# Moving the sorted groups two earlier, breaking the range checks into scheduled steps, and staging the three-part bf16 split of the node table A over four loop trips

A Trainium2 kernel in Tile, reviewed for correctness before it was run.

## The reference

~~~python
import numpy as np
import jax
import jax.numpy as jnp
def _softmax(x, axis=-1):
    return jax.nn.softmax(x, axis=axis)
def _gelu(x):
    return jax.nn.gelu(x, approximate=True)
def _silu(x):
    return jax.nn.silu(x)
def _sigmoid(x):
    return jax.nn.sigmoid(x)
def _layernorm(x, axis=-1, eps=1e-05):
    m = jnp.mean(x, axis=axis, keepdims=True)
    v = jnp.var(x, axis=axis, keepdims=True)
    return (x - m) / jnp.sqrt(v + eps)
def _scatter_add(tgt, idx, src, axis=0):
    return tgt.at[idx].add(src)
def _segment_sum(src, seg, n):
    return jax.ops.segment_sum(src, seg, n)
kernel_name = 'mk_gnn_resnorm_d1_gnn_r8_b32963'
def setup_inputs(seed: int=0):
    np.random.seed(seed)
    _w = jnp.asarray
    def _rec_inputs():
        import jax
        import jax.numpy as jnp
        _gk = jax.random.key(seed)
        x = -0.000202 + 1 * jax.random.normal(jax.random.fold_in(_gk, 1), (6250, 128), jnp.float32)
        src = jax.random.randint(jax.random.fold_in(_gk, 2), (100000,), 0, 6250, jnp.int32)
        dst = jax.random.randint(jax.random.fold_in(_gk, 3), (100000,), 0, 6250, jnp.int32)
        _o = jnp.argsort(dst, stable=True)
        src = src[_o]
        dst = dst[_o]
        edge_attr_4 = 0.000714719 + 1.00021 * jax.random.normal(jax.random.fold_in(_gk, 11), (100000, 4), jnp.float32)
        return (x, src, dst, edge_attr_4)
    x, src, dst, edge_attr_4 = _rec_inputs()
    def _L0_gnn_setup():
        import jax, jax.numpy as jnp
        import numpy as np
        N = 6250
        E = 100000
        H = 128
        ED = 4
        def layer_norm(x, g, b, eps=1e-05):
            mu = jnp.mean(x, axis=-1, keepdims=True)
            var = jnp.mean(jnp.square(x - mu), axis=-1, keepdims=True)
            return (x - mu) * jax.lax.rsqrt(var + eps) * g + b
        key = jax.random.key(seed)
        ks = jax.random.split(key, 12)
        def lin(k, fan_in, fan_out):
            bound = 1.0 / np.sqrt(fan_in)
            kw, kb = jax.random.split(k)
            W = jax.random.uniform(kw, (fan_in, fan_out), minval=-bound, maxval=bound, dtype=jnp.float32)
            b = jax.random.uniform(kb, (fan_out,), minval=-bound, maxval=bound, dtype=jnp.float32)
            return (W, b)
        node_features = jax.random.normal(ks[0], (N, H), dtype=jnp.float32)
        edge_index = jax.random.randint(ks[1], (2, E), 0, N, dtype=jnp.int32)
        edge_features = jax.random.normal(ks[2], (E, ED), dtype=jnp.float32)
        mW1, mb1 = lin(ks[3], 2 * H + ED, H)
        mW2, mb2 = lin(ks[4], H, H)
        uW1, ub1 = lin(ks[5], 2 * H, H)
        uW2, ub2 = lin(ks[6], H, H)
        ln_g = jnp.ones((H,), dtype=jnp.float32)
        ln_b = jnp.zeros((H,), dtype=jnp.float32)
        return {'node_features': node_features, 'edge_features': edge_features, 'mW1': mW1, 'mb1': mb1, 'mW2': mW2, 'mb2': mb2, 'uW1': uW1, 'ub1': ub1, 'uW2': uW2, 'ub2': ub2, 'ln_g': ln_g, 'ln_b': ln_b, 'edge_index': edge_index}
    _L0_gnn_all = _L0_gnn_setup()
    _L0_gnn_in = {k: v for k, v in _L0_gnn_all.items() if k in ('mW1', 'mb1', 'mW2', 'mb2', 'uW1', 'ub1', 'uW2', 'ub2', 'ln_g', 'ln_b')}
    del _L0_gnn_all
    return {'x': x, 'src': src, 'dst': dst, 'edge_attr_4': edge_attr_4, 'L0_gnn_mW1': _L0_gnn_in['mW1'], 'L0_gnn_mb1': _L0_gnn_in['mb1'], 'L0_gnn_mW2': _L0_gnn_in['mW2'], 'L0_gnn_mb2': _L0_gnn_in['mb2'], 'L0_gnn_uW1': _L0_gnn_in['uW1'], 'L0_gnn_ub1': _L0_gnn_in['ub1'], 'L0_gnn_uW2': _L0_gnn_in['uW2'], 'L0_gnn_ub2': _L0_gnn_in['ub2'], 'L0_gnn_ln_g': _L0_gnn_in['ln_g'], 'L0_gnn_ln_b': _L0_gnn_in['ln_b']}
def reference(x, src, dst, edge_attr_4, L0_gnn_mW1, L0_gnn_mb1, L0_gnn_mW2, L0_gnn_mb2, L0_gnn_uW1, L0_gnn_ub1, L0_gnn_uW2, L0_gnn_ub2, L0_gnn_ln_g, L0_gnn_ln_b):
    import jax
    import jax.numpy as jnp
    def _L0_gnn_ref(node_features, edge_features, mW1, mb1, mW2, mb2, uW1, ub1, uW2, ub2, ln_g, ln_b, edge_index):
        import jax, jax.numpy as jnp
        import numpy as np
        N = 6250
        E = 100000
        H = 128
        ED = 4
        def layer_norm(x, g, b, eps=1e-05):
            mu = jnp.mean(x, axis=-1, keepdims=True)
            var = jnp.mean(jnp.square(x - mu), axis=-1, keepdims=True)
            return (x - mu) * jax.lax.rsqrt(var + eps) * g + b
        src = edge_index[0]
        dst = edge_index[1]
        msg_in = jnp.concatenate([node_features[src], node_features[dst], edge_features], axis=1)
        h = jax.nn.silu(msg_in @ mW1 + mb1)
        messages = h @ mW2 + mb2
        aggregated = jax.ops.segment_sum(messages, dst, num_segments=N)
        upd_in = jnp.concatenate([node_features, aggregated], axis=1)
        u = jax.nn.silu(upd_in @ uW1 + ub1)
        updated = u @ uW2 + ub2
        return layer_norm(node_features + updated, ln_g, ln_b)
    edge_index = jnp.stack([src, dst])
    x = _layernorm(x + _L0_gnn_ref(x, edge_attr_4, L0_gnn_mW1, L0_gnn_mb1, L0_gnn_mW2, L0_gnn_mb2, L0_gnn_uW1, L0_gnn_ub1, L0_gnn_uW2, L0_gnn_ub2, L0_gnn_ln_g, L0_gnn_ln_b, edge_index), axis=-1)
    return x
~~~

## The kernel before

This version passed the check below.

Parts that the change does not touch are left out, as marked.

~~~python
from contextlib import ExitStack
from bisect import bisect_right
from math import ceil, floor, prod, sqrt
import concourse.bass as bass
import concourse.tile as tile
from concourse import mybir
from concourse.masks import make_identity
from concourse._compat import with_exitstack
F32 = mybir.dt.float32
I32 = mybir.dt.int32
F16 = mybir.dt.float16
BF16 = mybir.dt.bfloat16
AF = mybir.ActivationFunctionType
OP = mybir.AluOpType
AX = mybir.AxisListType
ENG = mybir.EngineType
PSUM = bass.MemoryType.PSUM
DRAM = bass.MemoryType.DRAM
P = 128
EPS = 1e-5
IN_RANGE = "indices of nodes, which the reference takes to be in range"
@with_exitstack
# ... lines 23 to 40 left out
):
    nc = tc.nc
    N, H = x.shape
    E, ED = edge_attr.shape
    assert H == P and mW1.shape[0] == 2 * H + ED
    NT = -(-N // P)
    NP = NT * P
    G = 8
    GE = G * P
    NG = -(-E // GE)
    assert NG <= P
    W = 80
    WS = 112
    NW = NP + W
    AW = 768
    K1 = W + ED
    RB = 14
    AHEAD = 4
    LEAD = 3
    PACE = 3.5
    NEAR = 2.5
    RAW = 5
    NM = 4
    NST = 3
    NC = 10
    EC = E // NC
    EQ = 80
    EJ = EC // EQ
    TI = -(-E // P)
    SQ = 112
    SK = NG * G // SQ
    assert NG % RB == 0 and EC * NC == E and EJ * EQ == EC and SQ * SK == NG * G
    BN = 4
    batches = [(BN * k, BN) for k in range(NT // BN - 1)]
    rest_t = NT - BN * len(batches)
    batches += [(NT - rest_t, rest_t - 2), (NT - 2, 2)]
    NB = len(batches)
    last = [G * k + G for k in range(NB - 2)] + [NG - 4, NG - 1]
    assert rest_t == 5 and last[NB - 3] == NG - 10
    Q0, QD, QN = 17, 5, 16
    by_sort = {Q0 + QD * q: q for q in range(QN)}
    listed = [g for g in range(NG) if g not in by_sort]
    R = QN * G
    SORTED = Q0 - 9
    S0 = 96
    HB = GE // 2
    SLACK = 400.0
    LISTS = 3
    assert R % 32 == 0 and W <= S0 and S0 + G * ED == P and listed[RAW] == RAW
    def turn_of(g):
        return listed.index(g)
    def stage_of(g):
        return next((j for j, l in enumerate(listed) if l >= g), len(listed))
    def x_stage(k):
        return stage_of(G * k - G - LEAD)
    def made_for(g):
        stage = stage_of(g - 4) - 1 if g in by_sort else turn_of(g) - LEAD
        return max(k for k in range(NB) if k < 2 or x_stage(k) + 2 < stage)
    def ahead(g, n):
        i = listed.index(g) + n
        return listed[i] if i < len(listed) else NG
    def window(b, half):
        def edge(node, sign):
            q = node * GE / N
            return q + sign * (sqrt(16 * max(q - q * q / GE, 0.0) + SLACK) + 1.5)
        lo = max(floor(edge(b * P, -1)), half * HB)
        hi = min(ceil(edge(min(b * P + P - 1, N - 1), 1)) + 1, half * HB + HB)
        return lo, hi
    consts = ctx.enter_context(tc.tile_pool(name="consts", bufs=1))
    dram = ctx.enter_context(tc.tile_pool(name="dram", bufs=1, space=DRAM))
    def groups(n, g):
        return [(i, min(g, n - i)) for i in range(0, n, g)]
    def tiles_of(g):
        return min(G, TI - g * G)
    def batch_of(g):
        return next(k for k in range(NB) if g <= last[k])
    def bcast(name, row):
        t = consts.tile([P, H], F32, name=name)
# ... lines 119 to 121 left out
    def counted(ins, to, share=1.0):
        work_at.append(work_at[-1] + share * max(P, prod(to.shape[1:])))
        product_at.append(ins)
    def matmul(to, *operands, share=1.0, **flags):
# ... lines 126 to 130 left out
    kept = edges.enter_context(tc.tile_pool(name="kept", bufs=1))
    gath = edges.enter_context(tc.tile_pool(name="gath", bufs=AHEAD + 2))
    work = edges.enter_context(tc.tile_pool(name="edge", bufs=2))
    node = edges.enter_context(tc.tile_pool(name="node", bufs=2))
    ps = edges.enter_context(tc.tile_pool(name="edge_ps", bufs=2, space=PSUM))
    ps1 = edges.enter_context(tc.tile_pool(name="one_ps", bufs=1, space=PSUM))
    start = ExitStack()
    first = start.enter_context(tc.tile_pool(name="first", bufs=1, side="right"))
    def wide():
        return ps.tile([P, G, P], F32, name="pre")
    def narrow():
        return ps1.tile([P, 2 * P], F32, name="pt")
    def bank():
        return ps1.tile([P, BN, P], F32, name="pn")
    src_l = first.tile([SQ, SK, P], I32, name="src_l")
# ... lines 146 to 148 left out
    w1 = consts.tile([P, 2, H], F32, name="w1")
    xs, xT = {}, {}
    def load_x(eng, k, pool, **kw):
        i0, n = batches[k]
        xs[k] = pool.tile([P, BN, H], F32, **kw)
        if i0 + n > nf:
            nc.vector.memset(xs[k][:, nf - i0, :], 0.0)
            eng.dma_start(xs[k][: N - nf * P, nf - i0, :], x[nf * P :])
        n = min(n, nf - i0)
        eng.dma_start(
            xs[k][:, :n, :], x[i0 * P : (i0 + n) * P].rearrange("(i p) c -> p i c", p=P)
        )
    def load_first(k):
        eng = nc.sync if k % 2 else nc.scalar
        if k < 2:
            load_x(eng, k, node, name="x", bufs=3)
        else:
            load_x(eng, k, first, name="xf", bufs=NX)
    load_first(0)
    load_first(1)
    nc.scalar.dma_start(w1, mW1[: 2 * H].rearrange("(s k) f -> k s f", k=P))
    NX = 8
    for k in range(2, 2 + NX):
        load_first(k)
    ident = consts.tile([P, P], F32, name="ident")
    make_identity(nc, ident)
    w_row_i = first.tile([P, W], I32, name="w_row_i")
    nc.gpsimd.iota(w_row_i, pattern=[[1, W]], base=0, channel_multiplier=0)
    p_row_i = first.tile([P, G], I32, name="p_row_i")
    nc.gpsimd.iota(p_row_i, pattern=[[P, G]], base=0, channel_multiplier=1)
    src_i = consts.tile([P, NG, G], I32, name="src_i")
    src_s = src_i.rearrange("c g i -> c (g i)")
    src_0 = first.tile([SQ, P], F32, name="src_0")
# ... lines 182 to 185 left out
    tab_a = dram.tile([NP, H], F32, name="tab_a")
    tab_b = dram.tile([NW, H], F32, name="tab_b")
    sd = dram.tile([4, QN * GE], F16, name="sd")
    ea_d = dram.tile([ED, NG * GE], F32, name="ea_d")
    rows, bases, near = {}, {}, {}
    paced, begun = [], {}
    def fetch(g):
        if g >= NG:
            return
        rows[g] = gath.tile([P, G, H], F32, name="ga")
        for i in range(tiles_of(g)):
            ins = nc.gpsimd.indirect_dma_start(
                out=rows[g][:, i, :],
                out_offset=None,
                in_=x if g < RAW else tab_a[:, :],
                in_offset=bass.IndirectOffsetOnAxis(ap=src_i[:, g, i : i + 1], axis=0),
            )
# ... lines 203 to 205 left out
    floor_i = first.tile([1, NG], I32, name="floor_i")
    ceil_i = first.tile([1, (NB + 1) * G], I32, name="ceil_i")
# ... lines 208 to 213 left out
    pos_i = first.tile([R, P], I32, name="pos_i")
# ... lines 215 to 218 left out
    dst_l = first.tile([P, GE], I32, name="dst_l")
    full, rest = divmod(E, GE)
    low = full // 32 * 32
    if rest:
        nc.vector.memset(dst_l[low:NG], N)
    nc.sync.dma_start(dst_l[:low], dst[: low * GE].rearrange("(p j) -> p j", j=GE))
    for k in range(low, full):
        nc.sync.dma_start(
            dst_l[k : k + 1], dst[k * GE : (k + 1) * GE].rearrange("(o j) -> o j", o=1)
# ... lines 228 to 233 left out
    w_row = ps1.tile([P, W], F32, name="w_row")
    A = kept.tile([P, NT, H], F32, name="A")
    nc.vector.tensor_copy(w_row, w_row_i)
    p_rows = consts.tile([P, G], F32, name="p_rows")
    nc.vector.tensor_copy(p_rows, p_row_i)
    p_col = p_rows[:, 0:1]
    p_less = consts.tile([P, G], F32, name="p_less")
    nc.vector.tensor_scalar(p_less, p_row_i, -1.0, None, op0=OP.mult)
    part_i = first.tile([P, 1], I32, name="part_i")
    nc.vector.tensor_scalar(part_i, p_row_i[:, 0:1], 2, None, op0=OP.logical_shift_right)
    part = consts.tile([P, 1], F32, name="part")
    nc.vector.tensor_scalar(part, part_i, -float(S0 // ED), None, op0=OP.add)
    ones = consts.tile([P, P], F32, name="ones")
    nc.vector.memset(ones, 1.0)
    eps = consts.tile([P, 1], F32, name="eps")
    nc.vector.memset(eps, EPS)
    zero = consts.tile([P, 1], F32, name="zero")
    nc.vector.memset(zero, 0.0)
    deg_s = []
    for k in range(3):
        deg_s.append(consts.tile([W, P], F32, name=f"deg_s{k}"))
        nc.vector.memset(deg_s[k], 0.0)
    def deg_at(g):
        s, i = divmod(g - 1, 4) if g else (-1, 0)
        return deg_s[(s + 1) % 3], 32 * i
    def deg_col(g):
        t, c = deg_at(g)
        return t[:, c : c + 1]
    rel = consts.tile([P, NG, G], F32, name="rel")
    base_p = consts.tile([P, NG], F32, name="base_p")
    base_i = consts.tile([1, NG], I32, name="base_i")
    off_i = consts.tile([1, NG], I32, name="off_i")
    bad_i = consts.tile([1, 1], I32, name="bad_i")
    rel_s = consts.tile([P, QN, G], F32, name="rel_s")
    apart = first.tile([R, 1], F32, name="apart")
    def to_row(col, n):
        pt = narrow()
        transpose(pt[0:1, :n], col, ident[:n, :n])
        return pt[0:1, :n]
    parts = {}
    def halves():
        return bank().rearrange("p i f -> p (i f)"), selected()
    def lists_1():
        base_c = first.tile([NG, 1], F32, name="base_c")
        nc.vector.tensor_copy(base_c, dst_l[:, 0:1])
        rel_n = first.tile([P, GE], F32, name="rel_n")[:NG]
        nc.vector.tensor_scalar(rel_n, dst_l, base_c, None, op0=OP.subtract)
        parts.update(base_c=base_c, rel_n=rel_n)
        nc.vector.memset(floor_i[:, 0:1], 0)
        nc.vector.memset(floor_i[:, last[NB - 2] + 1 :], batches[NB - 1][0] * P)
# ... lines 284 to 293 left out
    def lists_2():
        n = G // 2
        to = rel.rearrange("c g i -> c i g")
        for h, pt in enumerate(halves()):
            for i in range(n):
                at = (h * n + i) * P
                transpose(
                    pt[:, i * NG : (i + 1) * NG], parts["rel_n"][:, at : at + P], ident[:NG, :NG]
                )
            nc.vector.tensor_copy(
                to[:, h * n : h * n + n, :], pt[:, : n * NG].rearrange("c (i g) -> c i g", g=NG)
            )
        base_f = first.tile([1, NG], F32, name="base_f")
        nc.vector.tensor_copy(base_f, to_row(parts["base_c"], NG))
        parts["base_f"] = base_f
    def lists_3():
        base_f = parts["base_f"]
        p_b = narrow()
        matmul(p_b[:, :NG], ones[0:1, :], base_f, start=True, stop=True)
        nc.vector.tensor_scalar(base_p, p_b[:, :NG], p_col, None, op0=OP.add)
        off = first.tile([1, NG], F32, name="off")
        nc.vector.tensor_copy(off, floor_i)
        nc.vector.tensor_sub(off, base_f, off)
        nc.vector.tensor_scalar(off_i, off, 0.0, float(AW - W), op0=OP.max, op1=OP.min)
        lim = first.tile([1, NG], F32, name="lim")
        nc.vector.tensor_copy(lim, ceil_i[:, G // 2 : G // 2 + NG])
        nc.vector.tensor_tensor(base_i, base_f, lim, op=OP.min)
        parts.update(off=off, lim=lim)
    def rest_of_sources():
        src_n = first.tile([SQ, SK, P], F32, name="src_n")
# ... lines 324 to 327 left out
                transpose(pt[:, k * SQ : (k + 1) * SQ], src_n[:, k0 - 1 + k, :], ident[:SQ, :SQ])
            nc.vector.tensor_copy(src_s[:, k0 * SQ : (k0 + n) * SQ], pt[:, : n * SQ])
            k0 += n
    def checks(rel_n, base_f, off, lim, apart):
        far = first.tile([NG, 2], F32, name="far")
        nc.vector.tensor_reduce(far[:, 0:1], rel_n, AX.X, OP.max)
        nc.vector.tensor_reduce(far[:, 1:2], rel_n, AX.X, OP.min)
        mid = (W - 1) / 2
        nc.vector.tensor_scalar(far, far, -mid, None, op0=OP.add)
        nc.vector.tensor_mul(far, far, far)
        nc.vector.tensor_reduce(far[:, 0:1], far, AX.X, OP.max)
        worst = first.tile([1, 5], F32, name="worst")
        nc.vector.tensor_reduce(worst[:, 4:5], to_row(apart, R), AX.X, OP.max)
        nc.vector.tensor_scalar(worst[:, 4:5], worst[:, 4:5], -SLACK, None, op0=OP.add)
        nc.vector.tensor_reduce(worst[:, 0:1], to_row(far[:, 0:1], NG), AX.X, OP.max)
        nc.vector.tensor_scalar(worst[:, 0:1], worst[:, 0:1], -mid * mid, None, op0=OP.add)
        nc.vector.tensor_reduce(worst[:, 1:2], off, AX.X, OP.min)
        nc.vector.tensor_scalar(worst[:, 1:2], worst[:, 1:2], -1.0, None, op0=OP.mult)
        nc.vector.tensor_reduce(worst[:, 2:3], off, AX.X, OP.max)
        nc.vector.tensor_scalar(worst[:, 2:3], worst[:, 2:3], float(W - AW), None, op0=OP.add)
        nc.vector.tensor_sub(lim, base_f, lim)
        nc.vector.tensor_reduce(worst[:, 3:4], lim, AX.X, OP.max)
        nc.vector.tensor_reduce(worst[:, 0:1], worst, AX.X, OP.max)
        nc.vector.tensor_scalar(bad_i, worst[:, 0:1], 0.0, None, op0=OP.is_gt)
    turn = edges.enter_context(tc.tile_pool(name="turn", bufs=1))
    ea_l = {}
    def attributes(c):
        t = turn.tile([EQ, EJ * ED], F32, name="ea_l")
# ... lines 356 to 358 left out
    def attribute_rows(c):
        t = turn.tile([EQ, ED, EJ], F32, name="ea_t")
        nc.scalar.copy(t, ea_l.pop(c).rearrange("q (j d) -> q d j", d=ED))
        to = ea_d[:, c * EC : (c + 1) * EC]
        nc.scalar.dma_start(to.rearrange("d (q j) -> q d j", q=EQ), t)
    def destinations(g):
        near[g] = work.tile([P, GE], I32, name="near")[:W]
        n = min(GE, E - g * GE)
        if n < GE:
            nc.vector.memset(near[g][:, n:], N)
# ... lines 369 to 374 left out
    def turned_x(k, pt, pool, **kw):
# ... lines 376 to 378 left out
        xT[k] = pool.tile([P, BN * P], F32, **kw)
        nc.scalar.copy(xT[k][:, : n * P], pt[:, :n, :].rearrange("p i f -> p (i f)"))
    def product(k, part, pm):
        n = batches[k][1]
# ... lines 383 to 386 left out
    def make_b(k):
# ... lines 388 to 390 left out
        tb = node.tile([P, BN, H], F32, name="o")
# ... lines 392 to 398 left out
    def turned_first(k):
        pt = wide()
        if k < 2:
            turned_x(k, pt, node, name="xT", bufs=3)
        else:
            turned_x(k, pt, first, name="xT", bufs=2)
        return pt
# ... lines 406 to 423 left out
    for k in range(NM):
        mv.append(consts.tile([P, H], F32, name=f"mv{k}"))
# ... lines 426 to 428 left out
    def fill_ends():
        zeros = first.tile([W, H], F32, name="zeros")
        nc.vector.memset(zeros, 0.0)
        nc.sync.dma_start(tab_b[NP:NW], zeros)
        pad = first.tile([ED, NG * GE - E], F32, name="pad")
        nc.vector.memset(pad, 0.0)
        nc.sync.dma_start(ea_d[:, E:], pad)
    w2 = consts.tile([P, H], F32, name="w2")
    u1 = consts.tile([P, 2, H], F32, name="u1")
    u2 = consts.tile([P, H], F32, name="u2")
    mb2_row = consts.tile([1, H], F32, name="mb2_row")
    mb2_col = consts.tile([P, 1], F32, name="mb2_col")
    ub1_col = consts.tile([P, 1], F32, name="ub1_col")
    wc = consts.tile([P, H], F32, name="wc")
    bc_row = consts.tile([1, H], F32, name="bc_row")
    ub2_row = consts.tile([1, BN, H], F32, name="ub2_row")
# ... lines 445 to 457 left out
    def merged():
        pt = narrow()
        transpose(pt[:, :H], w2, ident)
        w2t = first.tile([P, H], F32, name="w2t")
        nc.scalar.copy(w2t, pt[:, :H])
        pw = narrow()
        matmul(pw[:, :H], w2t, u1[:, 1, :], start=True, stop=True)
        nc.scalar.copy(wc, pw[:, :H])
        pb = narrow()
        matmul(pb[0:1, :H], mb2_col, u1[:, 1, :], start=True, stop=True)
        nc.scalar.copy(bc_row, pb[0:1, :H])
    hbuf, stbuf = [], []
    for k in range(2):
        hbuf.append(kept.tile([P, G, H], F32, name=f"h{k}"))
    for k in range(NST):
        stbuf.append(consts.tile([P, GE], F32, name=f"st{k}"))
    ohbuf = []
    for k in range(NST + 1):
        ohbuf.append(kept.tile([P, G, WS], F32, name=f"oh{k}"))
# ... lines 477 to 503 left out
    def matrices(g):
# ... lines 505 to 507 left out
        nc.vector.tensor_scalar(
# ... lines 509 to 512 left out
            op0=OP.is_equal,
            op1=OP.add,
            accum_out=deg_col(g),
        )
# ... lines 517 to 523 left out
    def turned_rows(g):
# ... lines 525 to 528 left out
        xg[g] = first.tile([P, G, P], F32, name="xg", bufs=2)
        nc.scalar.copy(xg[g], px)
    def before_rows(g):
        if g >= NG:
# ... lines 533 to 575 left out
    def open_batch(k):
        acc[k] = node.tile([P, AW], F32, name="acc")
        deg[k] = node.tile([1, AW], F32, name="deg")
# ... lines 579 to 586 left out
    def count(g, pt):
        k = batch_of(g)
        waiting.append(g)
        if g % 4 == 0 or g in last:
# ... lines 591 to 594 left out
            waiting.clear()
    def add(g, pt):
        k = batch_of(g)
        to = acc[k][:, bass.ds(offs[g], W)]
# ... lines 599 to 603 left out
    var = consts.tile([P, 2 * BN, 2], F32, name="var")
    nc.vector.memset(var, 1.0)
    pu, uT, y_sb, z_sb = {}, {}, {}, {}
    def moments(to, v, n):
        for i in range(n):
            st = node.tile([P, 6], F32, name="bn")
            nc.vector.bn_stats(st, v[:, i, :])
            nc.vector.bn_aggr(to[:, i, :], st)
    def node_x(k):
        n = batches[k][1]
        pu[k] = (bank().rearrange("p i f -> p (i f)") if k < NB - 1 else selected())[:, : n * P]
        matmul(pu[k], u1[:, 0, :], xT.pop(k)[:, : n * P], start=True, stop=False)
    def node_u(k):
# ... lines 617 to 623 left out
        uT[k] = node.tile([P, BN, P], F32, name="uT", bufs=1)
        nc.scalar.activation(uT[k][:, :n].rearrange("p i f -> p (i f)"), p, AF.Silu, bias=ub1_col)
    def node_y(k):
# ... lines 627 to 632 left out
        y_sb[k] = node.tile([P, BN, H], F32, name="y", bufs=1)
# ... lines 634 to 637 left out
    def with_b(k):
        n = batches[k][1]
        z_sb[k] = node.tile([P, BN, H], F32, name="z")
# ... lines 641 to 643 left out
    def inverse(lo, hi, k=None):
        r = node.tile([P, 2, 2 * BN], F32, name="r")
# ... lines 646 to 667 left out
    def node_z(k, r):
        n = batches[k][1]
        y, z = y_sb.pop(k), z_sb[k]
        for i in range(n):
            nc.vector.scalar_tensor_tensor(
                z[:, i, :], y[:, i, :], r[:, 0, i : i + 1], z[:, i, :], op0=OP.mult, op1=OP.add
            )
        moments(var[:, BN:], z, n)
    def node_o(k, r):
        i0, n = batches[k]
        o = node.tile([P, BN, H], F32, name="o")
        scaled(o, z_sb.pop(k), r, BN, n)
        m = min(i0 + n, nf) - i0
        if m > 0:
            eng = nc.scalar if k < NB - 1 else nc.sync
            eng.dma_start(out[i0 * P : (i0 + m) * P].rearrange("(i p) f -> p i f", p=P), o[:, :m])
        if i0 + n > nf:
# ... lines 685 to 704 left out
    def turned_lists():
        picked = first.tile([P, QN, G], F32, name="picked")
        nc.vector.tensor_copy(picked, src_i[:, Q0 : Q0 + QN * QD : QD, :])
        pt = narrow()
        transpose(pt[:R, :P], picked.rearrange("c q i -> c (q i)"), ident)
        again = first.tile([P, QN, G], F32, name="picked")
        nc.vector.tensor_copy(again, rel[:, Q0 : Q0 + QN * QD : QD, :])
        transpose(pt[:R, P:], again.rearrange("c q i -> c (q i)"), ident)
        return pt
    def sort_steps():
        src_q = first.tile([R, P], I32, name="src_q")
        rel_i = first.tile([R, P], I32, name="rel_i")
        sign = first.tile([R, 5], F32, name="sign")
        keys = first.tile([R, 2, P], F32, name="keys")
        rel_q = first.tile([R, P], F32, name="rel_back")
        natural = first.tile([R, P], F32, name="natural")
        def cut(t, d, u, turn=False):
            v = t.rearrange("p (a x b) -> p a x b", x=2, b=1 << d)[:, :, u]
            return v[:, :, ::-1] if turn else v
        def make():
            pt = turned_lists()
# ... lines 726 to 728 left out
            bit = first.tile([R, 3], I32, name="bit")
            for k in range(3):
# ... lines 731 to 733 left out
                )
            nc.vector.tensor_scalar(sign[:, :3], bit, 2.0, -1.0, op0=OP.mult, op1=OP.add)
            nc.vector.tensor_tensor(sign[:, 3:], sign[:, 0:2], sign[:, 1:3], op=OP.mult)
            nc.vector.tensor_scalar(src_q, pt[:R, :P], float(GE), None, op0=OP.add)
            nc.vector.tensor_copy(rel_i, pt[:R, P:])
            nc.vector.scalar_tensor_tensor(
# ... lines 740 to 747 left out
        def stage(d, turn, last):
            of = keys[:, at[0]]
            at[0] = 1 - at[0]
            to = natural if last else keys[:, at[0]]
            for u, op in ((0, OP.min), (1, OP.max)):
                nc.vector.tensor_tensor(cut(to, d, u), cut(of, d, 0), cut(of, d, 1, turn), op=op)
        def signed(s):
            nc.vector.tensor_scalar(natural, natural, sign[:, s : s + 1], None, op0=OP.mult)
        def across(x, turn):
            other = rel_q
            nc.vector.stream_shuffle(other, natural, [p ^ x for p in range(32)])
            nc.vector.scalar_tensor_tensor(
                natural, other[:, ::-1] if turn else other, -1.0, natural, op0=OP.mult, op1=OP.max
            )
        def plain():
            nc.vector.tensor_scalar(keys[:, at[0]], natural, sign[:, 0:1], None, op0=OP.mult)
        todo = [make]
        for level in range(1, 11):
            if level > 7:
# ... lines 767 to 769 left out
                for x, turn, k in plan:
                    todo.append(lambda c=k if s is None else 3 + k: signed(c))
                    s = k
                    todo.append(lambda x=x, turn=turn: across(x, turn))
                todo.append(plain)
            top = min(level, 7) - 1
            for d in range(top, -1, -1):
                turn = level <= 7 and d == top and d > 0
                last = level >= 7 and d == 0
                todo.append(lambda d=d, turn=turn, last=last: stage(d, turn, last))
        def spread():
            k = natural.bitcast(I32)
            U = first.tile([R, 4, P], I32, name="fields")
# ... lines 783 to 786 left out
            V = first.tile([R, 4, P], F16, name="fields16")
            nc.vector.tensor_copy(V, U)
            nc.sync.dma_start(sd.rearrange("f (p c) -> p f c", c=P), V)
            nc.vector.tensor_copy(rel_q, U[:, 3])
        def turned_back():
            pt = narrow()
            transpose(pt[:, :R], rel_q, ident[:R, :R])
            nc.vector.tensor_copy(rel_s.rearrange("c q i -> c (q i)"), pt[:, :R])
        def distance():
            node_i = first.tile([R, P], I32, name="node_i")
# ... lines 797 to 800 left out
            nc.vector.tensor_scalar(
                q, node_i, -float(GE), GE / N, op0=OP.add, op1=OP.mult
            )
            d = natural
            nc.vector.scalar_tensor_tensor(
                d, pos_i, -1.0 / P, q, op0=OP.mult, op1=OP.add
            )
            nc.vector.tensor_mul(d, d, d)
            s = rel_i.bitcast(F32)
            nc.vector.tensor_scalar(s, q, 16.0 / GE, -16.0, op0=OP.mult, op1=OP.add)
            nc.vector.tensor_mul(s, s, q)
            nc.vector.tensor_add(d, d, s)
            nc.vector.tensor_reduce(apart, d, AX.X, OP.max)
        return todo + [spread, distance], turned_back
    sel = []
    def prepare():
        pool = edges.enter_context(tc.tile_pool(name="sel", bufs=1, side="right"))
        t = {
            "O": lambda: pool.tile([P, G // 2, HB], BF16, name="O", bufs=3),
            "sc": lambda: pool.tile([P, 2, GE], F16, name="sc"),
            "ar": lambda: pool.tile([P, GE], F16, name="ar"),
            "h": lambda: pool.tile([P, G, H], F32, name="h_s"),
            "hT": lambda: pool.tile([P, HB], F32, name="hT", bufs=2),
        }
        t["Oc"] = pool.tile([P, GE], F32, name="Oc")
        t["st"] = pool.tile([P, GE], F32, name="st_s")
        t["mv"] = pool.tile([P, H], F32, name="mv_s")
        t["at"] = pool.tile([P, P], F32, name="at_s")
# ... lines 829 to 831 left out
        t["low"] = pool.tile([P, NT, H], BF16, name="A_low")
        t["first"] = pool.tile([P, G + 1, 2, H], BF16, name="A_high")
        for i in range(G):
            nc.sync.dma_start(t["mv"][S0 + ED * i : S0 + ED * i + ED], mW1[2 * H :])
        sel.append(t)
    now = {}
    A_16 = A.rearrange("p i f -> p (i f)").bitcast(BF16).rearrange("p (i s f) -> p i s f", s=2, f=H)
    def parts_of(b):
        t = sel[0]
        upper = t["first"][:, b] if b < G + 1 else A_16[:, b - G - 1]
        return upper[:, 0], upper[:, 1], t["low"][:, b]
    def split(c):
        t = sel[0]
        b0 = c * G + min(c, 1)
        n = G + 1 if c == 0 else G
        upper = t["first"] if c == 0 else A_16[:, b0 - G - 1 :]
        a = A[:, b0 : b0 + n]
        nc.scalar.copy(upper[:, :n, 0], a)
        nc.vector.tensor_sub(a, a, upper[:, :n, 0])
        nc.scalar.copy(upper[:, :n, 1], a)
        nc.vector.tensor_sub(t["low"][:, b0 : b0 + n], a, upper[:, :n, 1])
    def load_sorted(g):
        t, q = sel[0], by_sort[g]
        cols = slice(q * GE, (q + 1) * GE)
        need_bases(g)
# ... lines 857 to 868 left out
    def sorted_matrices(g):
        t = sel[0]
        nc.vector.tensor_scalar(
            t["st"][:W],
# ... lines 873 to 875 left out
            op0=OP.is_equal,
            op1=OP.add,
            accum_out=deg_col(g),
        )
        nc.vector.tensor_scalar(t["Oc"], now["sc"][:, 1], p_col, None, op0=OP.is_equal)
    def picks(c):
        half, r0 = c // 2, c % 2 * (G // 2)
        O = sel[0]["O"]()
        key = now["sc"][:, 0, half * HB : (half + 1) * HB]
        for j in range(G // 2):
            r = r0 + j
            if j < 2:
                nc.vector.tensor_scalar(
                    O[:, j], key, p_rows[:, r : r + 1], None, op0=OP.is_equal
                )
            else:
                nc.scalar.activation(O[:, j], key, AF.Square, bias=p_less[:, r : r + 1])
        nc.scalar.activation(O[:, 2:], O[:, 2:], AF.Relu, bias=ones[:, 0:1], scale=-1.0)
        now[c] = O
    def selected():
        return ps1.tile([P, HB], F32, name="po")
    def attribute_part(half):
        t = sel[0]
        cols = slice(half * HB, (half + 1) * HB)
        px = bank().rearrange("p i f -> p (i f)")
# ... lines 901 to 905 left out
    def begin_half(half):
        t = sel[0]
        now["po"] = selected()
        matmul(
            now["po"], t["mv"], t["st"][:, half * HB : (half + 1) * HB], start=True, stop=False
        )
    def select(c):
        half, r0 = c // 2, c % 2 * (G // 2)
        O, po = now.pop(c), now["po"]
        todo = []
        for b in range(NT):
            if r0 <= b % G < r0 + G // 2:
                lo, hi = window(b, half)
                if lo < hi:
                    todo.append((b, lo - half * HB, hi - half * HB))
        for i, (b, lo, hi) in enumerate(todo):
            for a in parts_of(b):
                last_one = c % 2 == 1 and i == len(todo) - 1 and a.tensor is sel[0]["low"].tensor
                matmul(
                    po[:, lo:hi], a, O[:, b % G - r0, lo:hi],
                    start=False, stop=last_one, share=1 / 3,
                )
    def sorted_hidden(half):
        now["hT", half] = sel[0]["hT"]()
        nc.scalar.activation(now["hT", half], now.pop("po"), AF.Silu)
    def turned_hidden(g, half):
        if half == 0:
            h_s[g] = sel[0]["h"]()
        px = bank().rearrange("p i f -> p (i f)")
        hT = now.pop(("hT", half))
        for i in range(G // 2):
            transpose(px[:, i * P : (i + 1) * P], hT[:, i * P : (i + 1) * P], ident)
        nc.scalar.copy(
            h_s[g][:, half * G // 2 : (half + 1) * G // 2].rearrange("p i f -> p (i f)"), px
        )
# ... lines 941 to 956 left out
    def sorted_before(j):
        for k in by_sort:
            if stage_of(k) == j:
                add(k, sums(k))
        for k in by_sort:
            d = stage_of(k) - j
# ... lines 963 to 988 left out
    def tables():
# ... lines 990 to 996 left out
        for k in range(NB):
# ... lines 998 to 1006 left out
            if k == 6:
                attribute_rows(0)
            if k >= LISTS and k - LISTS < len(stages):
                stages[k - LISTS]()
            elif k >= LISTS:
                if not steps:
                    steps, turned_back = sort_steps()
                for step in steps[:3]:
                    step()
                steps = steps[3:]
        return steps, turned_back
    todo, turned_back = tables()
    tables_end = work_at[-1]
    open_batch(0)
# ... lines 1021 to 1028 left out
    for j, g in enumerate(listed):
# ... lines 1030 to 1033 left out
            merged()
        if g == SORTED:
            turned_back()
            checks(parts["rel_n"], parts["base_f"], parts["off"], parts["lim"], apart)
            start.close()
            prepare()
        if SORTED <= g < SORTED + 6:
            split(g - SORTED)
        for c in range(1, NC):
            at = stage_of(max(1, c * EC // GE - 9))
            if j == at:
                attributes(c)
# ... lines 1046 to 1052 left out
            turned_rows(g + 2)
        load(ahead(g, LEAD))
        matrices(ahead(g, 2))
        if g < SORTED:
            n = -(-len(todo) // (SORTED - g))
            for step in todo[:n]:
                step()
            todo = todo[n:]
        if g == last[NB - 2] + 1:
            node_y(NB - 2)
# ... lines 1063 to 1069 left out
            with_b(NB - 1)
            node_x(NB - 1)
        sorted_before(j)
        add(g, sums(g))
        sorted_behind(j)
        node_stage(j)
        if g == last[NB - 2]:
# ... lines 1077 to 1080 left out
    junk = node.tile([P, 1], F32, name="junk", bufs=1)
# ... lines 1082 to 1086 left out
    node_o(k, inverse(BN, BN + n))
    knots = [g for g in listed if g <= Q0 + 1 or g - 1 in by_sort or g > max(by_sort)]
    turns = [turn_of(g) for g in knots]
    for ins, g, i in paced:
        t = turn_of(g) + i / G
        t -= (PACE if g < NG - 2 else PACE - 1) + NEAR * max(0.0, 1 - (t - RAW - 1) / (2 * RAW))
        if g < RAW:
            until = tables_end * (G * g + i - 2) / (RAW * G - 2)
        else:
            k = bisect_right(turns, t) - 1
            share = (t - turns[k]) / (turns[k + 1] - turns[k])
            until = begun[knots[k]] + share * (begun[knots[k + 1]] - begun[knots[k]])
        tc.add_manual_dep(
# ... lines 1100 to 1106 left out
    def update(pool, acc, deg, x_sb, xT):
        with ExitStack() as nodes:
            keep = nodes.enter_context(tc.tile_pool(name=f"keep{pool}", bufs=1))
            work = nodes.enter_context(tc.tile_pool(name=f"node{pool}", bufs=2))
            ps = nodes.enter_context(tc.tile_pool(name=f"node_ps{pool}", bufs=2, space=PSUM))
            y = keep.tile([P, NT, H], F32, name="y")
            mv = keep.tile([P, NT, 2], F32, name="mv")
            BG = 4
            def moments(dst_mv, v):
                st = work.tile([P, 6], F32, name="st")
                nc.vector.bn_stats(st, v)
                nc.vector.bn_aggr(dst_mv, st)
            for i0, n in groups(NT, BG):
                cols = slice(i0 * P, (i0 + n) * P)
                ps_a = ps.tile([P, BG * P], F32, name="ps_a")
                nc.tensor.matmul(ps_a[:, : n * P], w2, acc[:, cols], start=True, stop=False)
                nc.tensor.matmul(ps_a[:, : n * P], mb2_row, deg[:, cols], start=False, stop=True)
                aT = work.tile([P, BG * P], F32, name="aT")
                nc.vector.tensor_copy(aT[:, : n * P], ps_a[:, : n * P])
                ps_u = ps.tile([P, BG * P], F32, name="ps_u")
# ... lines 1127 to 1130 left out
                uT = work.tile([P, BG, P], F32, name="uT")
# ... lines 1132 to 1134 left out
                ps_y = ps.tile([P, BG, H], F32, name="ps_y")
                for i in range(n):
                    nc.tensor.matmul(ps_y[:, i, :], uT[:, i, :], u2, start=True, stop=True)
                xu = work.tile([P, BG, H], F32, name="xu")
# ... lines 1139 to 1144 left out
            def inv_std(m, n):
                r = work.tile([P, 2, n], F32, name="r")
# ... lines 1147 to 1152 left out
            def store(tile_, i0, n):
                m = min(i0 + n, nf) - i0
                if m > 0:
                    nc.sync.dma_start(
# ... lines 1157 to 1161 left out
            BO = 7
            for i0, n in groups(NT, BO):
                cols = slice(i0, i0 + n)
                wide = lambda t: t[:, None, :].to_broadcast([P, n, H])
                xb = work.tile([P, BO, H], F32, name="xb")
                nc.gpsimd.tensor_add(xb[:, :n], x_sb[:, cols, :], wide(b_b))
                r = inv_std(mv[:, cols, :], n)
                z = work.tile([P, BO, H], F32, name="z")
# ... lines 1170 to 1179 left out
                mz = work.tile([P, BO, 2], F32, name="mz")
# ... lines 1181 to 1183 left out
                o = work.tile([P, BO, H], F32, name="o")
# ... lines 1185 to 1195 left out
    with tc.If(bad > 0):
        with tc.tile_pool(name="all", bufs=1) as whole:
            x_sb = whole.tile([P, NT, H], F32, name="x_sb")
# ... lines 1199 to 1202 left out
            acc_all = whole.tile([P, NW], F32, name="acc_all")
            deg_all = whole.tile([1, NW], F32, name="deg_all")
# ... lines 1205 to 1207 left out
            xT_all = whole.tile([P, NP], F32, name="xT_all")
            with tc.tile_pool(name="turned", bufs=2, space=PSUM) as turned:
                for i in range(NT):
                    pt = turned.tile([P, P], F32, name="pt")
# ... lines 1212 to 1214 left out
def general(tc, tab_a, tab_b, src_i, rel, base_p, ea_d, p_col, ident, mW1, acc, deg):
    nc = tc.nc
    NP, H = tab_a.shape
    _, NG, G = src_i.shape
    ED = ea_d.shape[0]
    GE = G * P
    WR = 144
    SPARE = NP
    NA = NP + P
    with ExitStack() as es:
        dram = es.enter_context(tc.tile_pool(name="g_dram", bufs=1, space=DRAM))
        keep = es.enter_context(tc.tile_pool(name="g_keep", bufs=1))
        ps = es.enter_context(tc.tile_pool(name="g_ps", bufs=1, space=PSUM))
        sums = dram.tile([NA, WR], F32, name="sums")
        zeros = keep.tile([P, WR], F32, name="zeros")
# ... lines 1230 to 1232 left out
        below = keep.tile([P, P], F32, name="below")
        col_i = keep.tile([P, P], I32, name="col_i")
        nc.gpsimd.iota(col_i, pattern=[[1, P]], base=0, channel_multiplier=-1)
        nc.vector.tensor_scalar(below, col_i, 0.0, None, op0=OP.is_lt)
        spare = keep.tile([P, 1], F32, name="spare")
        nc.vector.tensor_scalar(spare, p_col, float(SPARE), None, op0=OP.add)
        we = keep.tile([ED, H], F32, name="we")
        nc.sync.dma_start(we, mW1[2 * H :])
        dst_f = keep.tile([P, NG, G], F32, name="dst_f")
        base_b = keep.tile([P, NG], F32, name="base_b")
        nc.vector.tensor_scalar(base_b, base_p, p_col, None, op0=OP.subtract)
        nc.vector.tensor_tensor(
            dst_f, rel, base_b[:, :, None].to_broadcast([P, NG, G]), op=OP.add
        )
        h = keep.tile([P, G, WR], F32, name="h")
        nc.vector.memset(h[:, :, H:], 0.0)
        nc.vector.memset(h[:, :, H : H + 1], 1.0)
        with tc.For_i(0, NG, 1) as g:
            src_g = keep.tile([P, G], I32, name="src_g")
            nc.vector.tensor_copy(src_g, src_i[:, bass.ds(g, 1), :].rearrange("p g i -> p (g i)"))
            dst_g = keep.tile([P, G], F32, name="dst_g")
            nc.vector.tensor_copy(dst_g, dst_f[:, bass.ds(g, 1), :].rearrange("p g i -> p (g i)"))
            dst_gi = keep.tile([P, G], I32, name="dst_gi")
            nc.vector.tensor_copy(dst_gi, dst_g)
            ea_g = keep.tile([ED, GE], F32, name="ea_g")
            nc.sync.dma_start(ea_g, ea_d[:, bass.ds(g * GE, GE)])
            ga = keep.tile([P, G, H], F32, name="ga")
            gb = keep.tile([P, G, H], F32, name="gb")
# ... lines 1261 to 1268 left out
            pre = ps.tile([P, G, H], F32, name="pre")
# ... lines 1270 to 1273 left out
            s = keep.tile([P, G, H], F32, name="s")
# ... lines 1275 to 1277 left out
            for i in range(G):
                d = dst_g[:, i : i + 1]
                pd = ps.tile([P, P], F32, name="pd")
                nc.tensor.transpose(pd, d.to_broadcast([P, P]), ident)
                same = keep.tile([P, P], F32, name="same")
                nc.vector.tensor_tensor(same, pd, d.to_broadcast([P, P]), op=OP.is_equal)
                before = keep.tile([P, P], F32, name="before")
                nc.vector.tensor_mul(before, same, below)
                n_before = keep.tile([P, 1], F32, name="n_before")
                nc.vector.tensor_reduce(n_before, before, AX.X, OP.add)
                shift = keep.tile([P, 1], F32, name="shift")
# ... lines 1289 to 1292 left out
                row = keep.tile([P, 1], I32, name="row")
                nc.vector.tensor_add(row, shift, d)
                ph = ps.tile([P, WR], F32, name="ph")
                nc.tensor.matmul(ph, same, h[:, i, :], start=True, stop=True)
                hs = keep.tile([P, WR], F32, name="hs")
# ... lines 1298 to 1305 left out
        for i in range(NP // P):
            part = keep.tile([P, WR], F32, name="part")
            nc.sync.dma_start(part, sums[i * P : (i + 1) * P])
            p_s = ps.tile([P, P], F32, name="p_s")
            nc.tensor.transpose(p_s, part[:, :H], ident)
            nc.vector.tensor_copy(acc[:, i * P : (i + 1) * P], p_s)
            p_d = ps.tile([1, P], F32, name="p_d")
            nc.tensor.transpose(p_d, part[:, H : H + 1], ident)
            nc.vector.tensor_copy(deg[:, i * P : (i + 1) * P], p_d)
_INS = [
# ... lines 1316 to 1320 left out
_OUTS = [((6250, 128), "float32")]
def kernel(**inputs):
# ... lines 1323 to 1329 left out
    for name in _INS:
        a = _np.ascontiguousarray(inputs[name])
        arrays[f"in_{name}_dram"] = a
        args.append(nc.dram_tensor(f"in_{name}_dram", a.shape, _mybir.dt.from_np(a.dtype), kind="ExternalInput").ap())
    for i, (shape, dtype) in enumerate(_OUTS):
        dt = _mybir.dt.from_np(_np.dtype(dtype))
        args.append(nc.dram_tensor(f"out_{i}_dram", shape, dt, kind="ExternalOutput").ap())
# ... lines 1337 to 1342 left out
~~~

## The change

The sorted groups now begin at group 15 instead of 17, so preparation at group 8 has to finish in fewer trips. The end-of-sort checks become four small steps (`check_1` to `check_4`) that run with the other queued sort steps before group 8. The split of `A` into high, middle and low bf16 parts is cut into three phases placed at different points of a trip. It covers up to two pieces per trip, so ScalarE copies and VectorE subtractions overlap with other work instead of alternating.

~~~diff
--- before.py
+++ after.py
@@ -76,16 +76,17 @@
     batches += [(NT - rest_t, rest_t - 2), (NT - 2, 2)]
     NB = len(batches)
     last = [G * k + G for k in range(NB - 2)] + [NG - 4, NG - 1]
     assert rest_t == 5 and last[NB - 3] == NG - 10
-    Q0, QD, QN = 17, 5, 16
+    Q0, QD, QN = 15, 5, 16
     by_sort = {Q0 + QD * q: q for q in range(QN)}
     listed = [g for g in range(NG) if g not in by_sort]
     R = QN * G
-    SORTED = Q0 - 9
+    SORTED = Q0 - 7
     S0 = 96
     HB = GE // 2
     SLACK = 400.0
+    SPLIT = ((0, 1), (1, 3), (3, 5), (5, 6))
     LISTS = 3
     assert R % 32 == 0 and W <= S0 and S0 + G * ED == P and listed[RAW] == RAW
     def turn_of(g):
         return listed.index(g)
@@ -327,27 +328,33 @@
             for k in range(n):
                 transpose(pt[:, k * SQ : (k + 1) * SQ], src_n[:, k0 - 1 + k, :], ident[:SQ, :SQ])
             nc.vector.tensor_copy(src_s[:, k0 * SQ : (k0 + n) * SQ], pt[:, : n * SQ])
             k0 += n
-    def checks(rel_n, base_f, off, lim, apart):
-        far = first.tile([NG, 2], F32, name="far")
-        nc.vector.tensor_reduce(far[:, 0:1], rel_n, AX.X, OP.max)
-        nc.vector.tensor_reduce(far[:, 1:2], rel_n, AX.X, OP.min)
-        mid = (W - 1) / 2
+    mid = (W - 1) / 2
+    def check_1():
+        parts["far"] = first.tile([NG, 2], F32, name="far")
+        nc.vector.tensor_reduce(parts["far"][:, 0:1], parts["rel_n"], AX.X, OP.max)
+    def check_2():
+        far = parts["far"]
+        nc.vector.tensor_reduce(far[:, 1:2], parts["rel_n"], AX.X, OP.min)
         nc.vector.tensor_scalar(far, far, -mid, None, op0=OP.add)
         nc.vector.tensor_mul(far, far, far)
         nc.vector.tensor_reduce(far[:, 0:1], far, AX.X, OP.max)
-        worst = first.tile([1, 5], F32, name="worst")
-        nc.vector.tensor_reduce(worst[:, 4:5], to_row(apart, R), AX.X, OP.max)
-        nc.vector.tensor_scalar(worst[:, 4:5], worst[:, 4:5], -SLACK, None, op0=OP.add)
-        nc.vector.tensor_reduce(worst[:, 0:1], to_row(far[:, 0:1], NG), AX.X, OP.max)
-        nc.vector.tensor_scalar(worst[:, 0:1], worst[:, 0:1], -mid * mid, None, op0=OP.add)
+    def check_3():
+        off, lim = parts["off"], parts["lim"]
+        worst = parts["worst"] = first.tile([1, 5], F32, name="worst")
         nc.vector.tensor_reduce(worst[:, 1:2], off, AX.X, OP.min)
         nc.vector.tensor_scalar(worst[:, 1:2], worst[:, 1:2], -1.0, None, op0=OP.mult)
         nc.vector.tensor_reduce(worst[:, 2:3], off, AX.X, OP.max)
         nc.vector.tensor_scalar(worst[:, 2:3], worst[:, 2:3], float(W - AW), None, op0=OP.add)
-        nc.vector.tensor_sub(lim, base_f, lim)
+        nc.vector.tensor_sub(lim, parts["base_f"], lim)
         nc.vector.tensor_reduce(worst[:, 3:4], lim, AX.X, OP.max)
+    def check_4():
+        worst = parts["worst"]
+        nc.vector.tensor_reduce(worst[:, 4:5], to_row(apart, R), AX.X, OP.max)
+        nc.vector.tensor_scalar(worst[:, 4:5], worst[:, 4:5], -SLACK, None, op0=OP.add)
+        nc.vector.tensor_reduce(worst[:, 0:1], to_row(parts["far"][:, 0:1], NG), AX.X, OP.max)
+        nc.vector.tensor_scalar(worst[:, 0:1], worst[:, 0:1], -mid * mid, None, op0=OP.add)
         nc.vector.tensor_reduce(worst[:, 0:1], worst, AX.X, OP.max)
         nc.vector.tensor_scalar(bad_i, worst[:, 0:1], 0.0, None, op0=OP.is_gt)
     turn = edges.enter_context(tc.tile_pool(name="turn", bufs=1))
     ea_l = {}
@@ -810,9 +817,9 @@
             nc.vector.tensor_scalar(s, q, 16.0 / GE, -16.0, op0=OP.mult, op1=OP.add)
             nc.vector.tensor_mul(s, s, q)
             nc.vector.tensor_add(d, d, s)
             nc.vector.tensor_reduce(apart, d, AX.X, OP.max)
-        return todo + [spread, distance], turned_back
+        return todo + [spread, distance, check_1, check_2, check_3, check_4], turned_back
     sel = []
     def prepare():
         pool = edges.enter_context(tc.tile_pool(name="sel", bufs=1, side="right"))
         t = {
@@ -839,18 +846,23 @@
     def parts_of(b):
         t = sel[0]
         upper = t["first"][:, b] if b < G + 1 else A_16[:, b - G - 1]
         return upper[:, 0], upper[:, 1], t["low"][:, b]
-    def split(c):
-        t = sel[0]
+    def piece(c):
         b0 = c * G + min(c, 1)
-        n = G + 1 if c == 0 else G
-        upper = t["first"] if c == 0 else A_16[:, b0 - G - 1 :]
-        a = A[:, b0 : b0 + n]
-        nc.scalar.copy(upper[:, :n, 0], a)
-        nc.vector.tensor_sub(a, a, upper[:, :n, 0])
-        nc.scalar.copy(upper[:, :n, 1], a)
-        nc.vector.tensor_sub(t["low"][:, b0 : b0 + n], a, upper[:, :n, 1])
+        n = G if c else G + 1
+        upper = sel[0]["first"] if c == 0 else A_16[:, b0 - G - 1 : b0 - 1]
+        return A[:, b0 : b0 + n], upper, sel[0]["low"][:, b0 : b0 + n]
+    def split_high(c):
+        a, upper, _ = piece(c)
+        nc.scalar.copy(upper[:, :, 0], a)
+    def split_middle(c):
+        a, upper, _ = piece(c)
+        nc.vector.tensor_sub(a, a, upper[:, :, 0])
+        nc.scalar.copy(upper[:, :, 1], a)
+    def split_low(c):
+        a, upper, low = piece(c)
+        nc.vector.tensor_sub(low, a, upper[:, :, 1])
     def load_sorted(g):
         t, q = sel[0], by_sort[g]
         cols = slice(q * GE, (q + 1) * GE)
         need_bases(g)
@@ -1033,13 +1045,13 @@
         if g == 5:
             merged()
         if g == SORTED:
             turned_back()
-            checks(parts["rel_n"], parts["base_f"], parts["off"], parts["lim"], apart)
             start.close()
             prepare()
-        if SORTED <= g < SORTED + 6:
-            split(g - SORTED)
+        pieces = range(*SPLIT[g - SORTED]) if 0 <= g - SORTED < len(SPLIT) else ()
+        for c in pieces:
+            split_high(c)
         for c in range(1, NC):
             at = stage_of(max(1, c * EC // GE - 9))
             if j == at:
                 attributes(c)
@@ -1052,8 +1064,10 @@
         if g + 2 < RAW:
             turned_rows(g + 2)
         load(ahead(g, LEAD))
         matrices(ahead(g, 2))
+        for c in pieces:
+            split_middle(c)
         if g < SORTED:
             n = -(-len(todo) // (SORTED - g))
             for step in todo[:n]:
                 step()
@@ -1069,8 +1083,10 @@
         if g == NG - 1:
             with_b(NB - 1)
             node_x(NB - 1)
         sorted_before(j)
+        for c in pieces:
+            split_low(c)
         add(g, sums(g))
         sorted_behind(j)
         node_stage(j)
         if g == last[NB - 2]:
~~~

## The check

The check is the build for the chip, then a run in the instruction-level simulator with its race detector on. The run must end, and the outputs must be finite and agree with the reference within bounds. The ways it can end:

A. it passes
B. a data race: two accesses to the same memory (SBUF, PSUM or DRAM) that nothing orders, a PSUM bank conflict among them
C. a semaphore race: a wait that different increments can meet, or an increment or clear that is not ordered with a wait and can change what the wait sees
D. deadlock or hang: instructions wait on each other for ever, whether the build finds the cycle, the simulator stops, or the run times out
E. NaN or inf turns up in an output or on the way
F. wrong values: finite, but they differ from the reference by more than the check allows
G. a read of memory that was never written or still holds another tile's data, or an access out of bounds
H. the build refuses the kernel: no space, an operand or instruction that the hardware rules do not allow, or a check of the builder such as low-precision accumulation
I. the chip stops the program with an error

## The review, before the run

**Least trusted: the split of `A`, because its output reuses the storage of its input.** `A_16` is a bf16 view of `A`. Tile `i` of `A` (128 fp32) holds the high and middle parts of another block, 9 tiles further on. `piece(c)` gives these ranges:

- c=0: input `A[0:9]`, upper in the separate tile `first`.
- c=1: input `A[9:17]`, upper `A_16[0:8]`.
- c=2: input `A[17:25]`, upper `A_16[8:16]`.
- c=3: input `A[25:33]`, upper `A_16[16:24]`.
- c=4: input `A[33:41]`, upper `A_16[24:32]`.
- c=5: input `A[41:49]`, upper `A_16[32:40]`.

The upper part of piece c+1 lies on the input of piece c. The old `split(c)` finished all four instructions before the next piece began, so the reuse was safe. `SPLIT = ((0, 1), (1, 3), (3, 5), (5, 6))` now puts pieces 1 and 2 in trip g=9 and pieces 3 and 4 in trip g=10. The order there is high(1), high(2), middle(1), middle(2), low(1), low(2).

Trip 9 by hand:

1. high(2) writes `A_16[8:16, 0]`, the first 64 floats of `A[8]` to `A[15]`. Piece 1 still needs `A[9:17]`.
2. middle(1) runs `tensor_sub(a, a, upper[:, :, 0])` on `A[9:17]`. For tiles 9 to 15 and features below 64 it reads pairs of bf16 as fp32. It writes the fp32 difference back in place, which destroys high(2) for blocks 18 to 24.
3. middle(2) reads those bytes as bf16. Every even feature is now the low 16 bits of an fp32 difference, so its exponent field is arbitrary.
4. The copy in middle(2) overwrites the second half of `A[9]` to `A[15]` before low(1) reads it.

Tile orders these overlapping accesses in program order, as it did for the same overlaps in the old version. The damage is therefore deterministic and not a race.

**Finite or not.** The low 16 bits come from a bf16 entry with exponent near 0x7D, modified by the subtraction. If piece 1's high value lies two binades lower and its last mantissa bit is odd, the top exponent bit flips. 0x7D then becomes 0xFD, and 0x7F (|A| from 1 to 2) becomes 0xFF, which is Inf or NaN.

The entries of `A` have a standard deviation near 0.4, so about 1.3 % reach 1. Roughly 5e-4 of the 7·128·64 = 57344 words then get exponent 0xFF, which is tens of words per pair. `a - upper` carries Inf or NaN into the middle part, and Inf minus Inf into the low part.

In `select`, each part is the stationary operand against one-hot `O`. NaN times zero spoils that feature over the whole window, then Silu, the sums and the layer norm. Other words near 1e37 cancel in PSUM and erase the true preactivation. So values would be wrong even if none were non-finite. Pieces 3 and 4 repeat this in trip 10.

**Checked and found safe:**

- Cover: the pieces cover 9 + 5·8 = 49 tiles. Across trips the order is right: low(0) precedes high(1), low(2) precedes high(3), and low(4) precedes high(5).
- Constants: `SORTED` stays 8 and `R` stays 128. Groups 15 to 90 leave 94, 95 and 97 listed. `last` meets the sorted set at 40 and 80, as it did at 32 and 72 before.
- Checks: at g=7, `n` equals the rest of `todo`, so `check_4` runs before `start.close()`. `far` comes before its readers, and `apart` is written in `distance` before `check_4`.
- `turned_back` now comes after the checks. `rel_q` has no writer after `spread`.
- `check_4` takes the single `pt` bank in mid-trip through `to_row`. Its readers follow at once, so a slot cycle is unlikely, though some users of `pt` are in lines left out.
- low(5) now follows `sorted_before(11)`. Half 0 selects only blocks up to 27, so an early select of group 15 would not need low(5).

Chances: A 3 %, B 2 %, C 0 %, D 2 %, E 68 %, F 22 %, G 2 %, H 1 %, I 0 %.

Forecast: E.

## The result

The version produced NaN or inf.

~~~text
NonfiniteError: A_265 has 90 nan elements, 0.06866455078125%
~~~

## The repair

A later version passed the same check. Against the failing version:

~~~diff
--- before.py
+++ after.py
@@ -79,19 +79,19 @@
     assert rest_t == 5 and last[NB - 3] == NG - 10
     Q0, QD, QN = 15, 5, 16
     by_sort = {Q0 + QD * q: q for q in range(QN)}
     listed = [g for g in range(NG) if g not in by_sort]
     R = QN * G
     SORTED = Q0 - 7
     S0 = 96
     HB = GE // 2
     SLACK = 400.0
-    SPLIT = ((0, 1), (1, 3), (3, 5), (5, 6))
+    AC = NT // 4
     LISTS = 3
     assert R % 32 == 0 and W <= S0 and S0 + G * ED == P and listed[RAW] == RAW
     def turn_of(g):
         return listed.index(g)
     def stage_of(g):
         return next((j for j, l in enumerate(listed) if l >= g), len(listed))
     def x_stage(k):
         return stage_of(G * k - G - LEAD)
     def made_for(g):
@@ -831,32 +831,32 @@
         }
         t["Oc"] = pool.tile([P, GE], F32, name="Oc")
         t["st"] = pool.tile([P, GE], F32, name="st_s")
         t["mv"] = pool.tile([P, H], F32, name="mv_s")
         t["at"] = pool.tile([P, P], F32, name="at_s")
         nc.vector.memset(t["st"][S0 - 32 : S0], 0.0)
         nc.vector.memset(t["mv"][S0 - 32 : S0], 0.0)
         nc.vector.memset(t["at"][:, :S0], 0.0)
         t["low"] = pool.tile([P, NT, H], BF16, name="A_low")
-        t["first"] = pool.tile([P, G + 1, 2, H], BF16, name="A_high")
+        t["first"] = pool.tile([P, AC + 1, 2, H], BF16, name="A_high")
         for i in range(G):
             nc.sync.dma_start(t["mv"][S0 + ED * i : S0 + ED * i + ED], mW1[2 * H :])
         sel.append(t)
     now = {}
     A_16 = A.rearrange("p i f -> p (i f)").bitcast(BF16).rearrange("p (i s f) -> p i s f", s=2, f=H)
     def parts_of(b):
         t = sel[0]
-        upper = t["first"][:, b] if b < G + 1 else A_16[:, b - G - 1]
+        upper = t["first"][:, b] if b < AC + 1 else A_16[:, b - AC - 1]
         return upper[:, 0], upper[:, 1], t["low"][:, b]
     def piece(c):
-        b0 = c * G + min(c, 1)
-        n = G if c else G + 1
-        upper = sel[0]["first"] if c == 0 else A_16[:, b0 - G - 1 : b0 - 1]
+        b0 = c * AC + min(c, 1)
+        n = AC if c else AC + 1
+        upper = sel[0]["first"] if c == 0 else A_16[:, b0 - AC - 1 : b0 - 1]
         return A[:, b0 : b0 + n], upper, sel[0]["low"][:, b0 : b0 + n]
     def split_high(c):
         a, upper, _ = piece(c)
         nc.scalar.copy(upper[:, :, 0], a)
     def split_middle(c):
         a, upper, _ = piece(c)
         nc.vector.tensor_sub(a, a, upper[:, :, 0])
         nc.scalar.copy(upper[:, :, 1], a)
     def split_low(c):
@@ -1042,19 +1042,19 @@
         begun[g] = work_at[-1]
         if g == 2:
             weights()
         if g == 5:
             merged()
         if g == SORTED:
             turned_back()
             start.close()
             prepare()
-        pieces = range(*SPLIT[g - SORTED]) if 0 <= g - SORTED < len(SPLIT) else ()
+        pieces = [g - SORTED] if 0 <= g - SORTED < 4 else []
         for c in pieces:
             split_high(c)
         for c in range(1, NC):
             at = stage_of(max(1, c * EC // GE - 9))
             if j == at:
                 attributes(c)
             if j == at + 1:
                 attribute_rows(c)
         sorted_ahead(j)
~~~

## Which parts matter

Each of these was run through the same check:

- only the part of the repair at lines 1051 to 1051 (from `pieces = range(*SPLIT[g - SORTED]) if 0 <= g - SORTED < len(SPLIT) els`) of the failing version: read memory that it had not written, or went out of bounds ("RuntimeError: Attempt to read data for sbuf tensor A_low_1413 (id: 154) accessed memory that's potentially conflicting with /   - pos_i_155 (line 215, id: 26) /   - dst_l_259 (line 220, id: 32)")
- the repair without its part at lines 840 to 840 (from `t["first"] = pool.tile([P, G + 1, 2, H], BF16, name="A_high")`) of the failing version: was refused by the build ("AssertionError: tensor_copy free size mismatch: AP[0] has 1152 elements per partition, AP[1] has 1664 elements per partition /   line 1354, in kernel: kernel_body(tc, *args) /   line 1053, in kernel_body: split_high(c)")
- the repair without its part at lines 848 to 853 (from `upper = t["first"][:, b] if b < G + 1 else A_16[:, b - G - 1]`) of the failing version: was refused by the build ("AssertionError: tensor_copy free size mismatch: AP[0] has 1664 elements per partition, AP[1] has 1152 elements per partition /   line 1354, in kernel: kernel_body(tc, *args) /   line 1053, in kernel_body: split_high(c)")

## Why

**The fault.** `A_16` is a bf16 view of `A`. `piece(c)` puts the upper parts of a later piece on the fp32 input of the piece before it: `A_16[:, b0 - G - 1 : b0 - 1]`. With G = 8:

- Piece 1 reads `A[9:17]`, and its upper parts go to `A_16[0:8]`.
- Piece 2 reads `A[17:25]`, and its upper parts go to `A_16[8:16]`, which is the storage of `A[8]` to `A[15]`.

The old `split(c)` ran all four instructions of one piece before the next piece began, so that storage was dead by then. The new `SPLIT = ((0, 1), (1, 3), (3, 5), (5, 6))` gives trip g=9 pieces 1 and 2, and the three phase loops interleave them:

1. high(1), then high(2). The second writes bf16 highs over the first 64 floats of `A[8]` to `A[15]`.
2. middle(1) subtracts in place on `A[9:17]`. In tiles 9 to 15 it takes pairs of bf16 highs as fp32. That is finite, since the exponent comes from the odd feature. The fp32 difference it writes back destroys those highs.
3. middle(2) reads `A_16[8:16, 0]`. Its even features in tiles 9 to 15 are now the low 16 bits of an fp32 number, and some of these bit patterns are NaN.

**The message.** 90 is 0.06866455078125 % of 131072, and 131072 = 128 · 8 · 128. That is the size of one eight-tile operand, and it rules out the nine tiles of piece 0 and a 128×128 matmul operand. The bf16 input and the fp32 output of middle(2)'s `tensor_sub` both have this size. Both are in `A`, and a NaN going in gives a NaN coming out. This is the first place in code order where NaN can arise. Trip 10 repeats the pattern with pieces 3 and 4, but later: high(3) overwrites tiles that low(2) must read first.

**The repair.** `pieces = [g - SORTED] if 0 <= g - SORTED < 4 else []` is the cure. With one piece per trip, high, middle and low of a piece all come before the next piece's high. The overlap of storage remains, but it is harmless again.

That line alone cannot pass. Four pieces of the old size cover 9 + 3·8 = 33 of 49 tiles, so `low` for tiles 33 to 48 is never written. The run of that line alone stopped on a read of `A_low` whose bytes may belong to `pos_i` and `dst_l`, and reported no NaN.

The other lines make four pieces cover everything. `AC = NT // 4` is 12, and 13 + 3·12 = 49. `first` has to grow to 13 tiles together with the indices in `parts_of` and `piece`. Leaving out either one gives the build's mismatch of 1152 (9·128) against 1664 (13·128). They do not remove the overwrite by themselves; they are what the schedule change needs. The removed `SPLIT` is only cleanup.

The fault is removed, not hidden: the full repair passed the comparison with the reference.

**Not settled.** The message does not say which operand of which instruction was tested, whether Inf was present too, or how wrong the outputs would have been. Running each piece's three phases in full before the next piece of the same trip should also be correct (not run).

## On a chip

It would do harm on a chip as well (not run): the instructions, in the order in which the code gives them, overwrite values that are still needed, so blocks of the split table would hold garbage with NaN among it. That the values are overwritten rests on the code alone, and that NaN is among them also on the simulated run; the checker made it visible early.

## The review in hindsight

The forecast was right and the cause was the one named. The deciding step was to write out the input and output range of every piece and then list trip 9 as high(1), high(2), middle(1), middle(2). That put high(2) on `A[8]` to `A[15]` before middle(1) had read them.

The choice between E and F needed the further step of asking what the low half of an fp32 difference looks like when read as bf16.

One figure was low. "Roughly 5e-4 of the 7·128·64 = 57344 words" is about 29, and it counts one route only: a flipped top exponent bit with exponent 0x7F. The tool counted 90 NaN in one operand, about 1.6e-3 of those words if all of them come from the pair of pieces 1 and 2. The letter did not depend on it.

## What to carry to other kernels

When an in-place transform reuses its own input as storage for a later piece, write down the input and output range of every piece and find which piece still needs the bytes. Splitting such a transform into phases and running a phase over several pieces changes that order even though each piece's own instructions stay the same. Ordered overlapping accesses are no proof of safety: the wrong order in the code is carried out faithfully. When the number of pieces is changed to fit a schedule, add up what they cover, since an unwritten remainder is the next failure.
